# A change to a kernel

A Trainium2 kernel in raw Bass. Each change is traced through the code before it is run; then its result is given, and at the end why.

## The inputs

From the reference program:

~~~python
kernel_name = 'mk_xattn_ffn_d1_seqx_r4_959b85'
~~~

The reference program's inputs, by name, type and shape:

~~~text
x: float32 [4, 512, 256]
ctx_512: float32 [4, 1024, 128]
L0_xattn_Wk: float32 [256, 256]
L0_xattn_bk: float32 [256]
L0_xattn_Wq: float32 [256, 256]
L0_xattn_bq: float32 [256]
L0_xattn_Wv: float32 [256, 256]
L0_xattn_bv: float32 [256]
L0_xattn_Wck: float32 [128, 256]
L0_xattn_bck: float32 [256]
L0_xattn_Wcq: float32 [256, 256]
L0_xattn_bcq: float32 [256]
L0_xattn_Wcv: float32 [128, 256]
L0_xattn_bcv: float32 [256]
L0_xattn_Wp: float32 [256, 256]
L0_xattn_bp: float32 [256]
L0_ffn_router_scale: float32 [256]
L0_ffn_router_w: float32 [256, 8]
L0_ffn_gating_w: float32 [8, 2, 512, 256]
L0_ffn_linear_w: float32 [8, 512, 256]
L0_ffn_per_expert_scale: float32 [8]
~~~

## The kernel

This version passes the check below. Parts that the changes do not touch are left out, as marked.

~~~python
from contextlib import ExitStack
import numpy as np
import concourse.bass as bass
from concourse import mybir
F32 = mybir.dt.float32
BF16 = mybir.dt.bfloat16
I32 = mybir.dt.int32
ACT = mybir.ActivationFunctionType
ALU = mybir.AluOpType
AX = mybir.AxisListType
P = 128
B, T, C = 4, 512, 256
TC, CC = 1024, 128
H = 16
D = C // H
CH = C // P
QT = T // P
KS, KC = T // P, TC // P
GH = 4
NG = B * H // GH
VW = 32
E = 8
NSPLIT = 3
# ... lines 24 to 26 left out
SCALE = float(D) ** -0.5
LN_EPS = 1e-5
RMS_EPS = 1e-6
def reached(eng, sem, count):
    if not (isinstance(count, int) and count <= 0):
        eng.wait_ge(sem, count)
ROOT_STEPS = 6
def root_input(dve, var, eps, root, step, done, scale=1.0):
    dve.wait_ge(step, done)
    dve.tensor_scalar(root[:, 0, :], var, scale, eps, ALU.mult, ALU.add).then_inc(step, 1)
# ... lines 37 to 48 left out
def inverse_root(dve, var, eps, root, out, step, done, root_ready, roots, scale=1.0):
    root_input(dve, var, eps, root, step, done, scale)
    inverse_of_root(dve, root, out, step, done + 1, root_ready, roots)
def reached_apart(eng, sem, count, passed):
    if not (isinstance(count, int) and count <= 0):
        eng.wait_ge(sem, count)
        eng.sem_inc(passed, 1)
STEPS = KS + KC
# ... lines 57 to 61 left out
class Stacks:
    def __init__(self, ctx, nc, slot):
        def sb(name, shape, dt):
            return ctx.enter_context(nc.sbuf_tensor(f"{name}{slot}", shape, dt))
        self.q_self, self.k_self = sb("q_self", [P, GH, T], BF16), sb("k_self", [P, GH, T], BF16)
        self.q_cross, self.k_cross = sb("q_cross", [P, GH, T], BF16), sb("k_cross", [P, GH, TC], BF16)
        self.values = sb("values_in", [P, STEPS, GH * D], F32)
        self.self_loaded = ctx.enter_context(nc.semaphore(f"self_loaded{slot}"))
        self.cross_loaded = ctx.enter_context(nc.semaphore(f"cross_loaded{slot}"))
    def set_ones(self, eng, done, before):
        for i, t in enumerate((self.k_self, self.k_cross)):
            if before + i:
                eng.wait_ge(done, before + i)
            eng.memset(t[PAIR_ROWS:P].rearrange("p j t -> p (j t)").bitcast(F32), PAIR_OF_ONES).then_inc(done, 1)
# ... lines 76 to 83 left out
def load_stack(sp, dst, src, n, parts, loaded):
    rows = src.rearrange("b (g j) d p t -> (b g) p d j t", j=GH)
    for r, p in enumerate(parts):
        sp.dma_start(dst[r * D:(r + 1) * D], rows[n, p]).then_inc(loaded, 16)
LAST_CTX_JOB = ("split", "kc", 1, 1)
JOBS = [("split", "kc", 0, 0), ("turn", 0), ("value", KS + 0), ("turn", 1), ("split", "kc", 1, 0),
        ("split", "q", 0, 0), ("value", KS + 2), ("split", "kc", 0, 1), ("value", KS + 4),
        ("split", "q", 1, 0), ("value", KS + 6), LAST_CTX_JOB,
        ("split", "k", 0, 0), ("value", 0), ("split", "k", 1, 0),
        ("split", "qc", 0, 0), ("value", 2), ("split", "qc", 1, 0)]
MEASURE_JOB, ROOT_JOB, NORM_JOB = ("value", KS + 6), ("split", "k", 0, 0), ("split", "k", 1, 0)
CTX_SPLITS = sum(j[0] == "split" for j in JOBS[:JOBS.index(LAST_CTX_JOB) + 1])
# ... lines 96 to 99 left out
V_RUN = 2
V_RUNS = NV // V_RUN
assert NS % S_PSUM == 0 and NS % PARTS == 0 and NV % V_RUN == 0 and NS % 2 == 0 and NV % V_PSUM == 0
def build_projections(nc, a, scr, first_stacks, ones_set):
    with ExitStack() as ctx:
        def sb(name, shape, dt=F32):
            return ctx.enter_context(nc.sbuf_tensor(name, shape, dt))
        def sem(name):
            return ctx.enter_context(nc.semaphore(name))
# ... lines 109 to 114 left out
        ident = sb("ident_a", [P, P])
# ... lines 116 to 120 left out
        xnT = sb("xnT", [P, CH, T])
        proj = sb("proj", [P, 2, T])
        rest = sb("rest", [P, 2, T])
        parts = sb("parts", [P, PARTS, NSPLIT, T], BF16)
        v_out = sb("v_out", [P, V_RUNS, H // GH, 2 * V_RUN, GH * D])
        ps_split = [ctx.enter_context(nc.psum_tensor(f"ps_split{i}", [P, T], F32)) for i in range(S_PSUM)]
        ps_value = [ctx.enter_context(nc.psum_tensor(f"ps_value{i}", [P, 2, C], F32)) for i in range(V_PSUM)]
        ps_xT = ctx.enter_context(nc.psum_tensor("ps_xT", [P, T], F32))
# ... lines 129 to 140 left out
        block = ctx.enter_context(nc.Block())
        @block.sync
        def _(sp):
# ... lines 144 to 153 left out
            def body(b, last):
# ... lines 155 to 158 left out
                for job in JOBS:
                    if job == LAST_CTX_JOB and not last:
                        sp.wait_ge(split_mm, b * NS + CTX_SPLITS)
                        load_ctx(b + 1)
                    if job[0] == "split":
                        _, dst, m, blk = job
                        reached_apart(sp, part3, b * NS + s + 1 + 2, sp_passed)
                        cols = slice(blk * T, (blk + 1) * T)
# ... lines 167 to 169 left out
                    elif job[0] == "value":
                        v += 1
                        if v % V_RUN == 0:
                            reached_apart(sp, value_copied, b * NV + v + V_PSUM, sp_passed)
                            tiles = slice(job[1] + 2 - 2 * V_RUN, job[1] + 2)
# ... lines 175 to 191 left out
        def _(pool):
# ... lines 193 to 199 left out
            pool.memset(ident[:, :], 0.0).then_inc(ident_ready, 1)
            pool.wait_ge(ident_ready, 1)
            pool.affine_select(out=ident[:, :], in_=ident[:, :], compare_op=ALU.not_equal, fill=1.0,
                               base=0, pattern=[[-1, P]], channel_multiplier=1).then_inc(ident_ready, 1)
            pool.wait_ge(ident_ready, 2)
            first_stacks.set_ones(pool, ones_set, 0)
        @block.scalar
        def _(act):
# ... lines 208 to 212 left out
            def body(b, last):
# ... lines 214 to 217 left out
                for job in JOBS:
                    if job[0] == "turn":
                        c = job[1]
                        act.wait_ge(xT_ready, b * CH + c + 1 + CH)
                        act.activation(xnT[:, c, :], ps_xT[:, :], ACT.Identity).then_inc(xT_copied, 1)
                    if job[0] != "split":
                        continue
                    bias = b_col[job[1]][:, job[2]:job[2] + 1]
# ... lines 226 to 233 left out
                    if job == ROOT_JOB and not last:
# ... lines 235 to 243 left out
        def _(dve):
# ... lines 245 to 264 left out
            def body(b, last):
# ... lines 266 to 269 left out
                s = v = 0
                for job in JOBS:
                    if job[0] == "split":
                        dve.wait_ge(part1, b * NS + s + 1 + S_PSUM)
                        dve.wait_ge(part3, b * NS + s + 1)
                        dve.tensor_tensor(rest[:, s % 2, :], proj[:, s % 2, :], parts[:, s % PARTS, 0, :],
                                          ALU.subtract).then_inc(rest1, 1)
                        if s:
                            third_part(s - 1)
                        s += 1
                    elif job[0] == "value":
                        dve.wait_ge(value_mm, b * NV + v + 1)
                        dve.wait_ge(value_stored[v // V_RUN], b * 16 + 16)
                        bias = b_row["v" if job[1] < KS else "vc"]
                        at = v % V_RUN * 2
                        dve.tensor_tensor(v_out[:, v // V_RUN, :, at:at + 2, :].rearrange("p g k f -> p k g f"),
                                          ps_value[v % V_PSUM][:, :, :].rearrange("p k (g f) -> p k g f", g=H // GH),
                                          bias[:, :].rearrange("p (o g f) -> p o g f", o=1, g=H // GH)
                                          .to_broadcast([P, 2, H // GH, GH * D]), ALU.add)\
                           .then_inc(value_copied, 1)
                        v += 1
                    if job == MEASURE_JOB and not last:
                        measure(b + 1)
                    if job == NORM_JOB and not last:
                        norm(b + 1)
                third_part(NS - 1)
            measure(0)
            norm(0)
            dve.wait_ge(b_loaded, 16 * N_BIASES)
            with dve.Fori(0, B - 1) as b:
                body(b, False)
            body(B - 1, True)
        @block.tensor
        def _(pe):
            pe.sem_inc(xT_ready, CH)
            pe.wait_ge(ident_ready, 2)
            pe.wait_ge(wc_loaded, 16 * len(wc_in))
            with pe.Fori(0, B) as b:
                pe.wait_ge(ctx_loaded, (b + 1) * 16)
                s = v = 0
                for job in JOBS:
                    if job[0] == "turn":
                        c = job[1]
                        if c == 0:
                            pe.wait_ge(xn_ready, b + 1)
                        pe.wait_ge(xT_copied, b * CH + c + 1)
                        for j in range(QT):
                            ins = pe.transpose(ps_xT[:, j * P:(j + 1) * P], xn[:, j, c * P:(c + 1) * P], ident[:, :])
                        ins.then_inc(xT_ready, 1)
                    if job[0] == "split":
                        _, name, m, blk = job
                        pe.wait_ge(part1, b * NS + s + 1)
                        out = ps_split[s % S_PSUM][:, :]
                        if name == "q" and m == 0:
                            pe.wait_ge(w_loaded, 16 * len(w_in))
                            pe.wait_ge(xT_copied, b * CH + CH + 1)
                        if name == "kc":
                            ins = pe.matmul(out, wc_in["kc"][:, m * P:(m + 1) * P], ctx_in[:, blk * T:(blk + 1) * T],
                                            start=True, stop=True)
                        else:
                            for c in range(CH):
                                ins = pe.matmul(out, w_in[name][:, c, m * P:(m + 1) * P], xnT[:, c, :],
                                                start=(c == 0), stop=(c == CH - 1))
                        ins.then_inc(split_mm, 1)
                        s += 1
                    elif job[0] == "value":
                        pe.wait_ge(value_copied, b * NV + v + 1)
                        for j in (job[1], job[1] + 1):
                            out = ps_value[v % V_PSUM][:, j % 2, :]
                            if j >= KS:
                                ins = pe.matmul(out, ctx_in[:, (j - KS) * P:(j - KS + 1) * P], wc_in["vc"][:, :],
                                                start=True, stop=True)
                            else:
                                for c in range(CH):
                                    ins = pe.matmul(out, xnT[:, c, j * P:(j + 1) * P], w_in["v"][:, c, :],
                                                    start=(c == 0), stop=(c == CH - 1))
                        ins.then_inc(value_mm, 1)
                        v += 1
UNITS = 2 * GH * QT
SELF_UNITS = GH * QT
# ... lines 350 to 355 stand in the diff
    return range(SELF_UNITS + 2 * (k - KS), SELF_UNITS + 2 * (k - KS) + 2)
def build_attention(nc, scr, first_stacks, ones_set, y_all, experts):
    with ExitStack() as ctx:
        def sb(name, shape, dt=F32):
            return ctx.enter_context(nc.sbuf_tensor(name, shape, dt))
        def sem(name):
            return ctx.enter_context(nc.semaphore(name))
        stacks = [first_stacks, Stacks(ctx, nc, 1)]
        q_self, k_self = [t.q_self for t in stacks], [t.k_self for t in stacks]
        q_cross, k_cross = [t.q_cross for t in stacks], [t.k_cross for t in stacks]
        self_loaded, cross_loaded = [t.self_loaded for t in stacks], [t.cross_loaded for t in stacks]
        values = [sb(f"values{i}", [P, STEPS, GH * VW]) for i in range(2)]
        ident = sb("ident_b", [P, P])
        ident_h = sb("ident_bh", [P, P], BF16)
        mask_q = sb("mask_q", [P, P], BF16)
        mask_k = sb("mask_k", [P, P], BF16)
        neg_max = [sb(f"neg_max{i}", [P, GH * QT]) for i in range(2)]
        neg_rest = [sb(f"neg_rest{i}", [P, GH * QT]) for i in range(2)]
        neg_parts = [sb(f"neg_parts{i}", [P, NSPLIT, GH * QT], BF16) for i in range(2)]
        shift_rows = [sb(f"shift_rows{i}", [ROWS, P], BF16) for i in range(2)]
        probs = [sb(f"probs{i}", [P, GH, T]) for i in range(2)]
        sums = [sb(f"sums{i}", [P, T]) for i in range(2)]
# ... lines 378 to 387 stand in the diff
        shift_self = [sem(f"shift_self{i}") for i in range(2)]
        shift_cross = [sem(f"shift_cross{i}") for i in range(2)]
        pads_set, values_ready = sem("pads_set"), sem("values_ready")
        scores_ready, probs_ready, summed = sem("scores_ready"), sem("probs_ready"), sem("summed")
        unit_ready, unit_max = sem("unit_ready"), sem("unit_max")
        split_step, neg_split = sem("split_step"), sem("neg_split")
        rows_turned, sums_turned = sem("rows_turned"), sem("sums_turned")
        rows_copied, sums_copied = sem("rows_copied"), sem("sums_copied")
        inv_ready, scaled, y_added = sem("inv_ready"), sem("scaled"), sem("y_added")
        pe_passed, pool_passed, sp_passed = sem("pe_passed_b"), sem("pool_passed_b"), sem("sp_passed_b")
        block = ctx.enter_context(nc.Block())
        def groups(eng, group):
            group(0, 0, 1, False, True)
            with eng.Fori(0, (NG - 2) // 2) as i:
                group(i * 2 + 1, 1, i + 1, True, True)
                group(i * 2 + 2, 0, i + 2, True, True)
            group(NG - 1, 1, NG // 2, True, False)
        @block.sync
        def _(sp):
            stacks[1].load_self(sp, scr, 1)
            stacks[1].load_cross(sp, scr, 1)
            a, w_gate, w_down, experts_loaded = experts
            def load_weights(e, which):
                w, name = ((w_gate, "gating_w"), (w_down, "linear_w"))[which]
                m = w.shape[1] // E
                sp.dma_start(w[:, bass.ds(e * m, m)], a[name][:, bass.ds(e * m, m)]).then_inc(experts_loaded, 16)
            with sp.Fori(0, (NG - 2) // 2) as i:
                for s in range(2):
                    n = i * 2 + s
                    reached_apart(sp, summed, n * STEPS + KS, sp_passed)
                    stacks[s].load_self(sp, scr, n + 2)
                    reached_apart(sp, summed, n * STEPS + STEPS, sp_passed)
                    stacks[s].load_cross(sp, scr, n + 2)
                    load_weights(i, s)
            for which in range(2):
                load_weights(E - 1, which)
        @block.gpsimd
        def _(pool):
            pool.memset(ident[:, :], 0.0).then_inc(split_step, 1)
            pool.memset(ident_h[:, :], 0.0).then_inc(split_step, 1)
            pool.memset(mask_q[:, :], 0.0).then_inc(split_step, 1)
            pool.memset(mask_k[:, :], 0.0).then_inc(split_step, 1)
            pool.wait_ge(split_step, 4)
            for t in (ident, ident_h):
                pool.affine_select(out=t[:, :], in_=t[:, :], compare_op=ALU.not_equal, fill=1.0,
                                   base=0, pattern=[[-1, P]], channel_multiplier=1).then_inc(consts, 1)
            pool.affine_select(out=mask_q[:, :], in_=mask_q[:, :], compare_op=ALU.is_ge, fill=MASKED,
                               base=0, pattern=[[-1, P]], channel_multiplier=1).then_inc(consts, 1)
            pool.affine_select(out=mask_k[:, :], in_=mask_k[:, :], compare_op=ALU.is_ge, fill=MASKED,
                               base=0, pattern=[[1, P]], channel_multiplier=-1).then_inc(consts, 1)
            def split_maxima(kind, n):
                at = (n * 2 + kind) * 3 + 4
                nm, rest, parts = neg_max[kind], neg_rest[kind], neg_parts[kind]
                reached_apart(pool, unit_max, n * UNITS + SELF_UNITS * (kind + 1), pool_passed)
                pool.tensor_copy(parts[:, 0, :], nm[:, :]).then_inc(split_step, 1)
                pool.wait_ge(split_step, at + 1)
                pool.tensor_tensor(rest[:, :], nm[:, :], parts[:, 0, :], ALU.subtract).then_inc(split_step, 1)
                reached_apart(pool, split_step, at + 2, pool_passed)
                pool.tensor_copy(parts[:, 1, :], rest[:, :]).then_inc(split_step, 1)
                pool.wait_ge(split_step, at + 3)
                pool.tensor_tensor(parts[:, 2, :], rest[:, :], parts[:, 1, :], ALU.subtract).then_inc(neg_split, 1)
            def send_rows(kind, n, slot):
                stack = (q_self, q_cross)[kind][slot]
                reached_apart(pool, rows_copied, n * 2 + kind + 1, pool_passed)
                pool.dma_start(stack[PAIR_ROWS:PAIR_ROWS + SHIFT_ROWS].rearrange("p j t -> p (j t)"),
                               shift_rows[kind][:, :]).then_inc((shift_self, shift_cross)[kind][slot], 16)
            def place_values(n, slot, k):
                reached_apart(pool, cross_loaded[slot], k * LOAD_B, pool_passed)
                reached_apart(pool, summed, n * STEPS - STEPS, pool_passed)
                pool.tensor_copy(values[slot][:, :, :].rearrange("p k (j f) -> p (k j) f", j=GH)[:, :, 1:1 + D],
                                 stacks[slot].values[:, :, :].rearrange("p k (j f) -> p (k j) f", j=GH))\
                    .then_inc(values_ready, 1)
            def add_cross(n):
                pool.wait_ge(scaled, n * 2 + 2)
                y = y_all[:, n, :, :]
                pool.tensor_tensor(y, y, y_cross[:, :, :, :].rearrange("p q j d -> p q (j d)"), ALU.add)\
                    .then_inc(y_added, 1)
            def group(n, slot, k, prev, nxt):
                send_rows(1, n, slot)
                if prev:
                    add_cross(n - 1)
                if nxt:
                    split_maxima(0, n + 1)
                    send_rows(0, n + 1, 1 - slot)
                    place_values(n + 1, 1 - slot, k + (slot == 1))
                    split_maxima(1, n + 1)
            for v in values:
                pool.memset(v[:, :, :], 0.0).then_inc(pads_set, 1)
            pool.wait_ge(pads_set, 2)
            for v in values:
                pool.memset(v[:, :, :].rearrange("p k (j f) -> p (k j) f", j=GH)[:, :, 0:1], 1.0).then_inc(pads_set, 1)
            pool.wait_ge(pads_set, 4)
# ... lines 480 to 485 stand in the diff
        @block.scalar
# ... lines 487 to 493 stand in the diff
            def group(n, slot, k, prev, nxt):
                for step in range(STEPS):
                    off = step * P if step < KS else 0
                    reached(act, summed, n * STEPS + step - 1)
# ... lines 498 to 504 stand in the diff
                        if prev:
                            copy_sums(1, n - 1)
                    if step == KS:
                        copy_sums(0, n)
                    if step == KS + 4 and nxt:
                        copy_rows(0, n + 1)
            copy_rows(0, 0)
            groups(act, group)
            copy_sums(1, NG - 1)
        @block.vector
        def _(dve):
            def units(n, us):
                for u in us:
                    h, t = divmod(u % SELF_UNITS, QT)
                    kind = u // SELF_UNITS
                    scores = ps_max[u % 2][:, :] if kind else max_bank(u)[:, 0:(t + 1) * P]
                    dve.wait_ge(unit_ready, n * UNITS + u + 1)
# ... lines 522 to 528 stand in the diff
                dve.wait_ge(inv_ready, n * 2 + kind + 1)
                if kind:
                    reached(dve, y_added, n)
                    out = y_cross[:, :, :, :]
                else:
                    out = y_all[:, n, :, :].rearrange("p q (j d) -> p q j d", j=GH)
                dve.tensor_tensor(out, t[:, :, :, 1:1 + D], v.to_broadcast([P, QT, GH, D]), ALU.mult)\
                   .then_inc(scaled, 1)
            def group(n, slot, k, prev, nxt):
                for step in range(STEPS):
                    if nxt:
                        units(n + 1, units_of_step(step))
                    if step == 1 and prev:
# ... lines 542 to 550 stand in the diff
        def _(pe):
            def unit(n, u, slot):
                h, t = divmod(u % SELF_UNITS, QT)
                q = (q_self, q_cross)[u // SELF_UNITS][slot][0:PAIR_ROWS, h, t * P:(t + 1) * P]
                if u < SELF_UNITS:
                    reached(pe, unit_max, n * UNITS + (u - 3 if u >= MAX_BANKS else u // 2 - 1))
                    out = max_bank(u)
                    pe.matmul(out[:, 0:(t + 1) * P], q, k_self[slot][0:PAIR_ROWS, h, 0:(t + 1) * P],
                              start=True, stop=False)
                    pe.matmul(out[:, t * P:(t + 1) * P], ident_h[:, :], mask_q[:, :],
                              start=False, stop=True).then_inc(unit_ready, 1)
                    return
                before = u - SELF_UNITS
                reached(pe, unit_max, n * UNITS + (u - 1 if before >= 2 else SELF_UNITS - 2 + 2 * before))
                for c in range(TC // T):
# ... lines 566 to 576 stand in the diff
                              start=True, stop=False)
                    ins = pe.matmul(out[:, off:off + P], ident_h[:, :], mask_k[:, :], start=False, stop=True)
                else:
                    off = (step - KS) * P
                    ins = pe.matmul(out[:, :], k_cross[slot][0:last, h, off:off + P], q_cross[slot][0:last, h, :],
                                    start=True, stop=True)
                ins.then_inc(scores_ready, 1)
            def weigh(n, step, slot):
                off = step * P if step < KS else 0
                first = step in (0, KS)
                last = step in (KS - 1, STEPS - 1)
                if first:
                    reached(pe, sums_copied, n * 2 + (1 if step else 0))
                pe.wait_ge(probs_ready, (n * STEPS + step + 1) * GH)
                for h in range(GH):
                    ins = pe.matmul(ps_sum[h * VW:(h + 1) * VW, off:T], values[slot][:, step, h * VW:(h + 1) * VW],
# ... lines 593 to 617 stand in the diff
                    if step == 0:
                        pe.wait_ge(shift_self[slot], k * 16)
                        if nxt:
                            pe.wait_ge(self_loaded[1 - slot], (k + (slot == 1)) * LOAD_A)
                    if step == 1:
                        pe.wait_ge(values_ready, n + 1)
                    if step == KS:
                        pe.wait_ge(shift_cross[slot], k * 16)
                        if nxt:
                            pe.wait_ge(cross_loaded[1 - slot], (k + (slot == 1)) * LOAD_B)
                    if not nxt:
                        fill = ((), (), (), ())
                    elif step < KS:
                        fill = tuple((u,) for u in units_of_step(step))
                    else:
                        u0, u1 = units_of_step(step)
                        fill = ((u0,), (), (u1,), ())
                    for h in range(GH):
                        scores(n, step, h, slot)
                        for u in fill[h]:
                            unit(n + 1, u, 1 - slot)
                        if h == 1 and step:
                            weigh(n, step - 1, slot)
                        elif h == 1 and prev:
                            weigh(n - 1, STEPS - 1, 1 - slot)
                    if step == 0:
                        turn_rows(1, n)
                    elif step == KS + 4 and nxt:
                        turn_rows(0, n + 1)
                    if step == 1 and prev:
# ... lines 648 to 653 stand in the diff
                unit(0, u, 0)
            turn_rows(0, 0)
# ... lines 656 to 662 stand in the diff
TOPK = 2
HID = 512
HC = HID // P
NT = B * T // P
SLOT_TILES = NT * TOPK + E - 1
DUMP = B * T
def build_router_inputs(nc, a, y_all, x2_rows, out_rows, logits):
    with ExitStack() as ctx:
        def sb(name, shape, dt=F32):
            return ctx.enter_context(nc.sbuf_tensor(name, shape, dt))
        def sem(name):
            return ctx.enter_context(nc.semaphore(name))
        wp = sb("wp", [P, CH, C])
        wr = sb("wr", [P, CH, E])
        wr_scaled = sb("wr_scaled", [P, CH, E])
        router_scale = sb("router_scale", [P, CH])
        bp_row = sb("bp_row", [P, C])
        zero_rows = sb("zero_rows", [P, C])
        ident = sb("ident_c", [P, P])
        x1 = sb("x1", [P, NT, C])
        y_in = [sb(f"y_in{i}", [P, QT, C]) for i in range(2)]
        x2 = [sb(f"x2_{i}", [P, QT, C]) for i in range(2)]
        turned = [sb(f"turned{i}", [P, CH, T]) for i in range(2)]
        squares = sb("squares", [P, C])
        stats = sb("stats_c", [P, QT, 6])
        mean_var = sb("mean_var_c", [P, NT, 2])
        square_sum = sb("square_sum", [P, NT])
        rstd = sb("rstd_c", [P, NT])
        rms = sb("rms_c", [P, NT])
        rms_scaled = sb("rms_scaled", [P, NT])
        root = sb("root_c", [P, 3, NT])
        ps_T = [ctx.enter_context(nc.psum_tensor(f"ps_T{i}", [P, T], F32)) for i in range(CH)]
        ps_o = [[ctx.enter_context(nc.psum_tensor(f"ps_proj{s}{i}", [P, 2, C], F32)) for i in range(QT // 2)]
                for s in range(2)]
        ps_l = ctx.enter_context(nc.psum_tensor("ps_logits", [P, NT, E], F32))
        loaded, consts, wr_ready = sem("loaded_c"), sem("consts_c"), sem("wr_ready")
        x_loaded = [sem(f"x_loaded_c{i}") for i in range(2)]
        y_copied, T_ready, T_copied = sem("y_copied"), sem("T_ready"), sem("T_copied")
        products, x_biased, x1_ready = sem("products_c"), sem("x_biased"), sem("x1_ready")
        ln_step, root_ready, x2_ready = sem("ln_step_c"), sem("root_c_ready"), sem("x2_ready")
        squared, logits_ready = sem("squared"), sem("logits_ready")
        x1_stored, spare_stored = sem("x1_stored"), sem("spare_stored")
        x2_stored = [sem(f"x2_stored{i}") for i in range(2)]
        N_LOADS = 4
        ROWS_STEPS = 2 * QT
        sp_passed = sem("sp_passed_c")
        block = ctx.enter_context(nc.Block())
        def batches(eng, body):
            with eng.Fori(0, B // 2) as i:
                for s in range(2):
                    body(i * 2 + s, s, i + 1)
        @block.sync
        def _(sp):
            for b in range(B):
                reached(sp, x_loaded[b % 2], b // 2 * 16)
                sp.dma_start(x1[:, b * QT:(b + 1) * QT, :], a["x"][b].rearrange("(j p) c -> p j c", p=P))\
                  .then_inc(x_loaded[b % 2], 16)
                if b == 0:
                    sp.dma_start(wp[:, :, :], a["Wp"].rearrange("(c p) n -> p c n", p=P)).then_inc(loaded, 16)
                    sp.dma_start(wr[:, :, :], a["router_w"].rearrange("(c p) e -> p c e", p=P)).then_inc(loaded, 16)
                    sp.dma_start(router_scale[:, :], a["router_scale"]).then_inc(loaded, 16)
                    sp.dma_start(bp_row[:, :], a["bp"].rearrange("(o n) -> o n", o=1).to_broadcast([P, C]))\
                      .then_inc(loaded, 16)
            sp.wait_ge(consts, 3)
            for rows in (x2_rows, out_rows):
                sp.dma_start(rows[DUMP:DUMP + P], zero_rows[:, :]).then_inc(spare_stored, 16)
            def store_x1(b, s, k):
                reached_apart(sp, x1_ready, b + 1 + 2, sp_passed)
                sp.dma_start(out_rows[bass.ds(b * T, T)].rearrange("(j p) c -> p j c", p=P),
                             x1[:, bass.ds(b * QT, QT), :]).then_inc(x1_stored, 16)
            def store_x2(b, s, k):
                reached_apart(sp, x2_ready, b + 1, sp_passed)
                sp.dma_start(x2_rows[bass.ds(b * T, T)].rearrange("(j p) c -> p j c", p=P), x2[s][:, :, :])\
                  .then_inc(x2_stored[s], 16)
            batches(sp, store_x1)
            batches(sp, store_x2)
            sp.wait_ge(spare_stored, 16 * 2)
            sp.wait_ge(x1_stored, 16 * B)
            for s in range(2):
                sp.wait_ge(x2_stored[s], 16 * (B // 2 + 1))
        @block.gpsimd
        def _(pool):
            pool.memset(ident[:, :], 0.0).then_inc(consts, 1)
            pool.memset(zero_rows[:, :], 0.0).then_inc(consts, 1)
            pool.wait_ge(consts, 2)
            pool.affine_select(out=ident[:, :], in_=ident[:, :], compare_op=ALU.not_equal, fill=1.0,
                               base=0, pattern=[[-1, P]], channel_multiplier=1).then_inc(consts, 1)
            pool.wait_ge(loaded, 16 * N_LOADS)
            def add_bias(b, s, k):
                pool.wait_ge(x_loaded[s], k * 16)
                rows = x1[:, bass.ds(b * QT, QT), :]
                pool.tensor_tensor(rows, rows, bp_row[:, :].rearrange("p (o c) -> p o c", o=1).to_broadcast([P, QT, C]),
# ... lines 755 to 757 left out
        def _(act):
# ... lines 759 to 764 left out
            with act.Fori(0, B // 2) as i:
                for s in range(2):
                    b = i * 2 + s
                    act.wait_ge(T_ready, b * CH + CH)
                    act.activation(y_in[s][:, :, :].rearrange("p q (g f) -> p g q f", g=H // GH),
                                   y_all[:, bass.ds(b * (H // GH), H // GH), :, :], ACT.Identity).then_inc(y_copied, 1)
# ... lines 771 to 778 left out
        def _(dve):
# ... lines 780 to 787 left out
            def add_and_measure(b, s, k):
                dve.wait_ge(x_biased, b + 1)
                for i in range(QT // 2):
                    dve.wait_ge(products, 2 * b + i + 1 + 4)
                    rows = x1[:, b * QT + 2 * i:b * QT + 2 * i + 2, :]
                    ins = dve.tensor_tensor(rows, ps_o[s][i][:, :, :], rows, ALU.add)
# ... lines 794 to 819 left out
            inverse_root(dve, square_sum[:, :], RMS_EPS, root, rms[:, :], ln_step, B * ROWS_STEPS + ROOT_STEPS,
                         root_ready, 2, scale=1.0 / C)
# ... lines 822 to 828 left out
        def _(pe):
# ... lines 830 to 832 left out
            def turn(src, n):
                for c in range(CH):
                    pe.wait_ge(T_copied, n * CH + c + 1)
                    for j in range(QT):
                        ins = pe.transpose(ps_T[c][:, j * P:(j + 1) * P], src[:, j, c * P:(c + 1) * P], ident[:, :])
# ... lines 838 to 864 left out
def build_routing(nc, a, logits, slot_row, slot_weight, tile_expert):
    with ExitStack() as ctx:
        def sb(name, shape, dt=F32):
            return ctx.enter_context(nc.sbuf_tensor(name, shape, dt))
        def sem(name):
            return ctx.enter_context(nc.semaphore(name))
        top = sb("top", [P, NT])
        shifted = sb("shifted", [P, NT, E])
        probs = sb("probs_d", [P, NT, E])
# ... lines 874 to 888 left out
        before = sb("before", [P, E, E])
# ... lines 890 to 908 left out
        ps_place = ctx.enter_context(nc.psum_tensor("ps_place", [P, NT, E], F32))
        ps_count = ctx.enter_context(nc.psum_tensor("ps_count", [P, NT, E], F32))
        ps_slots = ctx.enter_context(nc.psum_tensor("ps_slots", [P, 2, SLOT_TILES], F32))
        loaded, consts, step = sem("loaded_d"), sem("consts_d"), sem("step_d")
# ... lines 913 to 915 left out
        block = ctx.enter_context(nc.Block())
# ... lines 917 to 921 left out
        def _(pool):
# ... lines 923 to 939 left out
            assert done[0] == N_CONSTS
        @block.scalar
        def _(act):
            act.wait_ge(shifted_ready, 1)
            act.activation(probs[:, :, :], shifted[:, :, :], ACT.Exp).then_inc(exp_ready, 1)
        @block.vector
        def _(dve):
# ... lines 947 to 973 left out
            link(dve.tensor_reduce(total[:, :], probs[:, :, :], AX.X, ALU.add))
            link(dve.reciprocal(total[:, :], total[:, :]))
            link(dve.tensor_tensor(probs[:, :, :], probs[:, :, :], along(total, E), ALU.mult))
            link(dve.tensor_tensor(work[:, :, :], probs[:, :, :], either[:, :, :], ALU.mult))
# ... lines 978 to 981 left out
            link(dve.tensor_tensor(weight_all[:, :, :], probs[:, :, :], along(total, E), ALU.mult))
# ... lines 983 to 997 left out
            for k in range(TOPK):
# ... lines 999 to 1008 left out
                for v, value in enumerate((token, weight[k])):
# ... lines 1010 to 1039 left out
def build_experts(nc, x2_rows, out_rows, slot_row, slot_weight, tile_expert, w_gate, w_down,
                  experts_loaded):
    with ExitStack() as ctx:
        def sb(name, shape, dt=F32):
            return ctx.enter_context(nc.sbuf_tensor(name, shape, dt))
        def sem(name):
            return ctx.enter_context(nc.semaphore(name))
        ident = sb("ident_e", [P, P])
# ... lines 1048 to 1056 left out
        ps_gate = [[ctx.enter_context(nc.psum_tensor(f"ps_gate{i}{j}", [P, HID], F32)) for j in range(2)]
                   for i in range(2)]
        ps_xT = ctx.enter_context(nc.psum_tensor("ps_xT_e", [P, CH, P], F32))
        ps_hT = ctx.enter_context(nc.psum_tensor("ps_hT", [P, HC, P], F32))
        ps_y = [ctx.enter_context(nc.psum_tensor(f"ps_y{i}", [P, C], F32)) for i in range(2)]
# ... lines 1062 to 1069 left out
        block = ctx.enter_context(nc.Block())
        LAST = SLOT_TILES - 1
        assert LAST % 2 == 0
# ... lines 1073 to 1080 left out
        def _(pool):
            pool.memset(ident[:, :], 0.0).then_inc(consts, 1)
            pool.wait_ge(consts, 1)
            pool.affine_select(out=ident[:, :], in_=ident[:, :], compare_op=ALU.not_equal, fill=1.0,
                               base=0, pattern=[[-1, P]], channel_multiplier=1).then_inc(consts, 1)
            pool.wait_ge(consts, 2)
            def gather(t, s, k):
                reached(pool, x_turned, t - 1)
# ... lines 1089 to 1115 left out
        def _(act):
            def tile(t, s, k):
                act.wait_ge(x_turned, t + 1)
                reached(act, gates_ready, (t - 1) * 2)
                act.activation(xT[s][:, :, :], ps_xT[:, :, :], ACT.Copy).then_inc(x_copied, 1)
                act.wait_ge(gates_ready, t * 2 + 1)
                reached(act, hidden_ready, t - 1)
# ... lines 1123 to 1125 left out
        def _(dve):
            def tile(t, s, k):
                dve.wait_ge(gelu_ready, t + 1)
                dve.wait_ge(gates_ready, t * 2 + 2)
                reached(dve, h_turned, t - 1)
# ... lines 1131 to 1133 left out
                reached(dve, down_ready, t - 1)
                dve.tensor_copy(hiddenT[s][:, :, :], ps_hT[:, :, :]).then_inc(h_copied, 1)
                dve.wait_ge(down_ready, t + 1)
                reached(dve, added, t * 16 - 16)
# ... lines 1138 to 1141 left out
        def _(pe):
            def turn_x(t, s, k):
                pe.wait_ge(gathered[s], k * 16)
                reached(pe, x_copied, t)
                for c in range(CH):
                    ins = pe.transpose(ps_xT[:, c, :], x_in[s][:, c * P:(c + 1) * P], ident[:, :])
# ... lines 1148 to 1150 left out
            def gate(t, s, j, e):
                if j == 0:
                    pe.wait_ge(x_copied, t + 1)
                    reached(pe, hidden_ready, t - 1)
# ... lines 1155 to 1159 left out
            def turn_hidden(t, s, k):
                pe.wait_ge(hidden_ready, t + 1)
                reached(pe, h_copied, t)
                for c in range(HC):
                    ins = pe.transpose(ps_hT[:, c, :], hidden[s][:, c * P:(c + 1) * P], ident[:, :])
                ins.then_inc(h_turned, 1)
            def down(t, s, e):
                pe.wait_ge(h_copied, t + 1)
                reached(pe, y_ready, t - 1)
# ... lines 1169 to 1198 left out
def build_program(nc, a, out_rows):
    scr = {n: nc.dram_tensor(f"scr_{n}", [B, H, D, NSPLIT, TC if n == "kc" else T], BF16).ap()
           for n in ("q", "k", "qc", "kc")}
    scr["v"] = nc.dram_tensor("scr_v", [B, H // GH, P, STEPS, GH * D], F32).ap()
    x2_rows = nc.dram_tensor("x2_rows", [DUMP + P, C], F32).ap()
    with ExitStack() as ctx:
        def sb(name, shape, dt=F32):
            return ctx.enter_context(nc.sbuf_tensor(name, shape, dt))
        y_all = sb("y_all", [P, NG, QT, GH * D])
# ... lines 1208 to 1213 left out
        experts_loaded = ctx.enter_context(nc.semaphore("experts_loaded"))
        first_stacks = Stacks(ctx, nc, 0)
        ones_set = ctx.enter_context(nc.semaphore("ones_set"))
        build_projections(nc, a, scr, first_stacks, ones_set)
        build_attention(nc, scr, first_stacks, ones_set, y_all, (a, w_gate, w_down, experts_loaded))
# ... lines 1219 to 1222 left out
def kernel(**inputs):
# ... lines 1224 to 1226 left out
    def columns(v):
        return v.reshape(-1, P).T
# ... lines 1229 to 1237 left out
    for name, v in laid.items():
        v = np.ascontiguousarray(v)
        arrays[f"in_{name}"] = v
        args[name] = nc.dram_tensor(f"in_{name}", v.shape, mybir.dt.from_np(v.dtype), kind="ExternalInput").ap()
    out = nc.dram_tensor("out_rows", [DUMP + P, C], F32, kind="ExternalOutput").ap()
    build_program(nc, args, out)
    r = run_bass_kernel_spmd(nc, [arrays], core_ids=[0])
    return r.results[0]["out_rows"][:DUMP].reshape(B, T, C)
~~~

## The check

Each version is built for the chip and then run in the instruction-level simulator with its race detector on. The run must end, and the outputs must be finite and agree with the reference within bounds. A version can fail by a data race, a semaphore race, a deadlock, NaN or inf, wrong values, a read of memory that it has not written, or a refusal by the build. The simulator fills memory that was never written with NaN and refuses most reads of bytes that still belong to an earlier tile. The race detector takes semaphore waits and drains, with what follows from them, as order. Queue order serves between TensorE's matmuls and transposes, except in the row-tile case below; on another engine it does not order a compute instruction's write after an earlier compute instruction's read, whatever the distance. It also counts as data races, when nothing orders them, two engines on one PSUM bank and 32-partition quadrant, reads included; two matmuls from different row tiles of one tiling mode into one bank and quadrant; and two Pool instructions in which different Q7 cores both read or both write the same 16 partitions, the cores being counted from each operand's start partition. A wait on an engine's compute instruction covers its earlier compute instructions. Most reads of SBUF or PSUM bytes last written under another tensor's name are refused, padding included.

## Change 1, to the kernel above

~~~diff
--- before.py
+++ after.py
@@ -350,6 +350,14 @@
 MAX_BANKS = 4
 assert E == (NG - 2) // 2 + 1
 ROWS = NSPLIT * GH * QT
+BANKS = 3
+BANK_JOBS = []
+for _step in range(STEPS):
+    BANK_JOBS += [("score", _step * GH + h) for h in range(GH)]
+    BANK_JOBS += {0: [("rows", 1)], 1: [("sums", 1)], KS + 2: [("sums", 0)], KS + 4: [("rows", 0)]}.get(_step, [])
+assert len(BANK_JOBS) % BANKS == 1
+BANK_OF = {job: i % BANKS for i, job in enumerate(BANK_JOBS)}
+BANK_OF[BANK_JOBS[-1]] = 1
 def units_of_step(k):
     if k < KS:
         return range(GH * k, GH * k + GH)
@@ -378,10 +386,12 @@
         inv = [sb(f"inv{i}", [P, GH * QT]) for i in range(2)]
         y_cross = sb("y_cross", [P, QT, GH, D])
         ps_max = [ctx.enter_context(nc.psum_tensor(f"ps_max{i}", [P, TC], F32)) for i in range(2)]
-        ps_score = [ctx.enter_context(nc.psum_tensor(f"ps_score{i}", [P, T], F32)) for i in range(2)]
+        ps_turn = [ctx.enter_context(nc.psum_tensor(f"ps_turn{i}", [P, T], F32)) for i in range(BANKS)]
         ps_sum = ctx.enter_context(nc.psum_tensor("ps_sum", [P, T], F32))
-        ps_turn = ctx.enter_context(nc.psum_tensor("ps_turn", [P, T], F32))
-        turn_h = ps_turn[:, :].bitcast(BF16)
+        def bank(job):
+            return ps_turn[BANK_OF[job]]
+        def rows_bank(kind):
+            return bank(("rows", kind))[:, :].bitcast(BF16)[0:ROWS, 0:P]
         def max_bank(u):
             return ps_max[u % MAX_BANKS // 2][:, u % 2 * T:(u % 2 + 1) * T]
         consts = sem("consts_b")
@@ -480,6 +490,9 @@
             split_maxima(0, 0)
             send_rows(0, 0, 0)
             place_values(0, 0, 1)
+            pool.wait_ge(values_ready, 1)
+            stacks[1].set_ones(pool, ones_set, 2)
+            pool.wait_ge(ones_set, 4)
             split_maxima(1, 0)
             groups(pool, group)
             add_cross(NG - 1)
@@ -487,7 +500,7 @@
         def _(act):
             def copy_rows(kind, n):
                 act.wait_ge(rows_turned, n * 2 + kind + 1)
-                act.activation(shift_rows[kind][:, :], turn_h[0:ROWS, 0:P], ACT.Copy).then_inc(rows_copied, 1)
+                act.activation(shift_rows[kind][:, :], rows_bank(kind), ACT.Copy).then_inc(rows_copied, 1)
             def copy_sums(kind, n):
                 act.wait_ge(summed, n * STEPS + (STEPS if kind else KS))
                 act.activation(sums[kind][:, :], ps_sum[:, :], ACT.Copy).then_inc(sums_copied, 1)
@@ -498,7 +511,8 @@
                     for h in range(GH):
                         g = (n * STEPS + step) * GH + h
                         act.wait_ge(scores_ready, g + 1)
-                        act.activation(probs[step % 2][:, h, off:T], ps_score[h % 2][:, off:T], ACT.Exp, scale=SCALE)\
+                        act.activation(probs[step % 2][:, h, off:T], bank(("score", step * GH + h))[:, off:T], ACT.Exp,
+                                       scale=SCALE)\
                            .then_inc(probs_ready, 1)
                     if step == 0:
                         copy_rows(1, n)
@@ -522,7 +536,7 @@
                     dve.tensor_reduce(neg_max[kind][:, h * QT + t:h * QT + t + 1], scores,
                                       AX.X, ALU.max, negate=True).then_inc(unit_max, 1)
             def normalise(kind, n):
-                t = ps_turn[:, :].rearrange("p (q j f) -> p q j f", q=QT, j=GH)
+                t = bank(("sums", kind))[:, :].rearrange("p (q j f) -> p q j f", q=QT, j=GH)
                 v = inv[kind][:, :].rearrange("p (q j f) -> p q j f", q=QT, j=GH)
                 dve.wait_ge(sums_turned, n * 2 + kind + 1)
                 dve.reciprocal(v, t[:, :, :, 0:1]).then_inc(inv_ready, 1)
@@ -542,9 +556,7 @@
                         normalise(1, n - 1)
                     if step == KS + 2:
                         normalise(0, n)
-            units(0, range(SELF_UNITS))
-            stacks[1].set_ones(dve, ones_set, 2)
-            units(0, range(SELF_UNITS, UNITS))
+            units(0, range(UNITS))
             groups(dve, group)
             normalise(1, NG - 1)
         @block.tensor
@@ -566,11 +578,22 @@
                     ins = pe.matmul(ps_max[u % 2][:, c * T:(c + 1) * T], q,
                                     k_cross[slot][0:PAIR_ROWS, h, c * T:(c + 1) * T], start=True, stop=True)
                 ins.then_inc(unit_ready, 1)
+            def take_bank(job, n):
+                at = BANK_JOBS.index(job)
+                back = next(d for d in range(1, len(BANK_JOBS)) if BANK_OF[BANK_JOBS[at - d]] == BANK_OF[job])
+                kind, which = BANK_JOBS[at - back]
+                m = n if back <= at else n - 1
+                if kind == "score":
+                    reached(pe, probs_ready, m * STEPS * GH + which + 1)
+                elif kind == "rows":
+                    if which or not (isinstance(m, int) and m == NG - 1):
+                        reached(pe, rows_copied, m * 2 + (2 if which else 3))
+                else:
+                    reached(pe, scaled, m * 2 + (0 if which else 1))
+                return bank(job)
             def scores(n, step, h, slot):
-                g = (n * STEPS + step) * GH + h
-                reached(pe, probs_ready, g - 1)
                 last = PAIR_ROWS + SHIFT_ROWS
-                out = ps_score[h % 2]
+                out = take_bank(("score", step * GH + h), n)
                 if step < KS:
                     off = step * P
                     pe.matmul(out[:, off:T], k_self[slot][0:last, h, off:off + P], q_self[slot][0:last, h, off:T],
@@ -593,25 +616,16 @@
                                     probs[step % 2][:, h, off:T], start=first, stop=last, tile_position=(0, h * VW))
                 ins.then_inc(summed, 1)
             def turn_rows(kind, n):
-                if kind:
-                    pe.wait_ge(rows_copied, n * 2 + 1)
-                else:
-                    reached(pe, scaled, n * 2 - 1)
+                if not (isinstance(n, int) and n + kind == 0):
+                    take_bank(("rows", kind), n if kind else n - 1)
                 reached_apart(pe, neg_split, n * 2 + kind + 1, pe_passed)
-                pe.transpose(turn_h[0:ROWS, 0:P], neg_parts[kind][:, :, :].rearrange("p s j -> p (s j)"),
+                pe.transpose(rows_bank(kind), neg_parts[kind][:, :, :].rearrange("p s j -> p (s j)"),
                              ident_h[:, :]).then_inc(rows_turned, 1)
             def turn_sums(kind, n):
-                if kind:
-                    if not (isinstance(n, int) and n == NG - 1):
-                        pe.wait_ge(rows_copied, n * 2 + 4)
-                    else:
-                        pe.wait_ge(scaled, n * 2 + 1)
-                else:
-                    pe.wait_ge(rows_copied, n * 2 + 2)
-                    reached(pe, scaled, n * 2)
+                out = take_bank(("sums", kind), n + 1 if kind else n)
                 pe.wait_ge(sums_copied, n * 2 + kind + 1)
                 for t in range(QT):
-                    ins = pe.transpose(ps_turn[:, t * P:(t + 1) * P], sums[kind][:, t * P:(t + 1) * P], ident[:, :])
+                    ins = pe.transpose(out[:, t * P:(t + 1) * P], sums[kind][:, t * P:(t + 1) * P], ident[:, :])
                 ins.then_inc(sums_turned, 1)
             def group(n, slot, k, prev, nxt):
                 for step in range(STEPS):
@@ -648,6 +662,8 @@
                         turn_sums(1, n - 1)
                     if step == KS + 2:
                         turn_sums(0, n)
+                if not prev:
+                    pe.wait_ge(ones_set, 4)
             pe.wait_ge(consts, 4)
             pe.wait_ge(self_loaded[0], LOAD_A)
             for u in range(SELF_UNITS):
@@ -656,7 +672,7 @@
             pe.wait_ge(cross_loaded[0], LOAD_B)
             for u in range(SELF_UNITS, UNITS):
                 unit(0, u, 0)
-            pe.wait_ge(ones_set, 4)
+            pe.wait_ge(ones_set, 2)
             groups(pe, group)
             weigh(NG - 1, STEPS - 1, (NG - 1) % 2)
             turn_sums(1, NG - 1)
~~~

### Trace

1. The diff, in order.
- Constants hunk: adds `BANKS = 3`, `BANK_JOBS`, `BANK_OF`, and moves the last job to bank 1.
- PSUM hunk: `ps_score` (2 banks) and `ps_turn` (1) become three `ps_turn{i}`; helpers `bank` and `rows_bank` appear.
- Pool prologue: `stacks[1].set_ones` arrives with waits on `values_ready` and `ones_set`.
- ACT: `copy_rows` and the Exp read their bank through the table.
- DVE: `normalise` reads `bank(("sums", kind))`; `set_ones` leaves DVE.
- PE: `take_bank` replaces the waits in `scores`, `turn_rows` and `turn_sums`.
- PE: `ones_set` is waited at 2 before the groups, and at 4 at the end of the group without `prev`.

2. The table. `STEPS` = 12 and `GH` = 4, so there are 48 scores and 4 turns: 52 jobs, and 52 % 3 = 1 satisfies the assert. Indices: step 0 is 0-3, rows1 4, step 1 5-8, sums1 9, step 2 10-13, step 6 26-29, sums0 30, step 7 31-34, step 8 35-38, rows0 39, step 9 40-43, step 11 48-51. Index 51 gets bank 1. The PE group issues `turn_rows(1, n)` after step 0, `turn_sums(1, n-1)` after step 1, `turn_sums(0, n)` after step 6 and `turn_rows(0, n+1)` after step 8, which matches the table.

3. PSUM space: `ps_max` is 2 × 4 KiB = 4 banks, `ps_turn` 3, `ps_sum` 1. That makes exactly the 8 banks the Trainium skill gives per partition.

4. Pool `set_ones`: are the memsets ordered on Pool? The first waits `ones_set >= 2`, which the projections' Pool calls reach; the second waits 3; then `pool.wait_ge(ones_set, 4)`. `pool.wait_ge(values_ready, 1)` precedes them, so neighbouring Pool instructions are separated by completions. The PE reads slot 1's ones rows only in scores of group 1, after the wait for 4 at the end of group 0; units read only `0:PAIR_ROWS`. Slot 0's ones are covered by the wait for 2. This is in order.

5. Bank reuse around the wrap. Index 0 looks back to index 48 (back = 4, `m = n - 1`, which = 44), index 1 to 51 (which 47), index 2 to 50 (which 46). In group 0 these counts are negative and skipped. Does index 0 of group 0 then overwrite bank 0 while `copy_rows(0, 0)` still reads it, rows0 being index 39 and so bank 0? Before step 0's scores stands `pe.wait_ge(shift_self[slot], k * 16)`; that DMA follows Pool's wait on `rows_copied`, so the ACT read has ended.

6. Skipped jobs. In group 0 sums1 is not issued, and index 12 waits `scaled >= 0`, which is nothing. Is index 6's Exp done? Index 11 has already waited on index 8, `probs_ready >= 8`, and ACT's Exp for index 6 is increment 6. In group 15 rows0 is not issued and index 42 skips its wait; index 41 has waited on index 38, later than index 36. Both are covered.

7. Turn reuse in a middle group n. Rows1 (index 4, bank 1) waits Exp which 1; index 7 waits `rows_copied >= 2n + 2`. Sums0 (index 30) is followed by index 33, waiting `scaled >= 2n + 1`. Rows0 is followed by index 42, waiting `2n + 3`, the copy of rows 0 of n+1. Sums1 is followed by index 12, waiting `scaled >= 2n`, which `normalise(1, n - 1)` supplies. Each names the last reader. Each wait comes after the work it needs has been issued: for index 33, DVE normalises at step 6, and its units there were fed by the PE at step 6. No cycle appears inside the loop.

8. ACT's probability buffers: step s waits `summed >= 12n + s - 1`, supplied by the weigh the PE issues at step s-1 after head 1. The PE is never behind a bank that depends on that Exp in reverse. Operands are legal: ACT and DVE read PSUM, and the bf16 transpose writes 128 contiguous columns through a bitcast from a bank's start.

9. The tail of the PE program. After `groups(pe, group)` come `weigh(NG - 1, STEPS - 1, ...)` and `turn_sums(1, NG - 1)`. With `NG` = 16, `out = take_bank(("sums", kind), n + 1 if kind else n)` calls `take_bank(("sums", 1), 16)`. There `at` = 9; the look-back meets index 8 (bank 2), 7 (bank 1) and 6 (bank 0), so `back` = 3. Since 3 <= 9, `m = n` = 16. Index 6 is `("score", 5)`, so the line is `reached(pe, probs_ready, m * STEPS * GH + which + 1)` = 16 × 48 + 6 = 774.

10. Can `probs_ready` reach 774? Its increments are the Exp's `.then_inc(probs_ready, 1)`: 16 groups × 12 × 4 = 768. The last `weigh` waits (15 × 12 + 12) × 4 = 768, so the count carries no offset. There is no group 16, and ACT's only work after its groups is `copy_sums(1, NG - 1)`. The score branch has no guard for the missing group; the rows branch has one for `m == NG - 1`. The removed code treated this tail apart with `pe.wait_ge(scaled, n * 2 + 1)`. So the PE waits for ever at 774, and DVE's `normalise(1, NG - 1)` waits on `sums_turned`, Pool's last `add_cross` on `scaled`.

11. Does anything fail before the tail? Steps 4 to 8 leave no unordered pair on the three banks, the ones rows or the sums. Loop trips with symbolic n never reach `m` = 16: the last loop group is n = 14, and group 15 asks at most for its own scores.

12. Weighing: the wait for 774 increments when only 768 exist does not depend on the schedule and is met at the end of attention. No earlier race was found. The forecast is a hang.

Verdict before the run: it deadlocks (chance of passing: 3 in 100).

### Result

The version deadlocked.

~~~text
DeadlockException: Deadlock detected!
simulate(): machine quiescent with 7 timeline(s) still parked — deadlock:
  The program has branches, so an instruction said to be still to come may never run.
  Core 0: PE is stuck at I-4275 (EventSemaphore, just before kernel.py:628): probs_ready (Sem142) is 768 and must be >= 774. Everything found on this core that adds to it has run; ACT I-2165 (Activation, kernel.py:514) is the last in program order.
  Core 0: DVE is stuck at I-2631 (Reciprocal, kernel.py:542): sums_turned (Sem149) is 31 and must be >= 32. PE I-4279 (Matmult, kernel.py:628) would add 1, but comes 4 instructions after I-4275, where PE is stuck.
  Core 0: SP is stuck at I-4292 (EventSemaphore, just before kernel.py:734): barrier_Pool_Activation_PE_DVE_SP_release (Sem97) is 0 and must be >= 1. PL I-4295 (EventSemaphore, just before kernel.py:761) would add 4, but comes 4 instructions after I-1376, where PL is stuck; 3 more instructions would add to it.
  Core 0: ACT is stuck at I-4286 (EventSemaphore, just after kernel.py:506): barrier_Pool_Activation_PE_DVE_SP_release (Sem97) is 0 and must be >= 1. PL I-4295 (EventSemaphore, just before kernel.py:761) would add 4, but comes 4 instructions after I-1376, where PL is stuck; 3 more instructions would add to it.
  Core 0: PL is stuck at I-1376 (TensorTensor, kernel.py:473): scaled (Sem153) is 31 and must be >= 32. DVE I-2634 (TensorTensor, kernel.py:549) would add 1, but comes 2 instructions after I-2631, where DVE is stuck.
~~~

## Trying a fix

Steps 9 and 10 found this fault. PE at I-4275 must see `probs_ready` at 774 and has 768; line 628 is likely the transpose of the last `turn_sums`. DVE at `sums_turned` 31 of 32 and Pool at `scaled` 31 of 32 follow. The repair must name bank 0's true last reader, `score` 44 of group 15, count 765; 768 includes it.

~~~diff
--- before.py
+++ after.py
@@ -585,5 +585,8 @@
                 m = n if back <= at else n - 1
                 if kind == "score":
-                    reached(pe, probs_ready, m * STEPS * GH + which + 1)
+                    done = m * STEPS * GH + which + 1
+                    if isinstance(m, int) and m == NG:
+                        done = NG * STEPS * GH
+                    reached(pe, probs_ready, done)
                 elif kind == "rows":
                     if which or not (isinstance(m, int) and m == NG - 1):
~~~

The tail now waits for 768, a count that the message shows as reached and that covers every Exp. The sums of kind 0 left bank 0 before index 33 of group 15, which waited `scaled` at 31, so the transposes have no reader left to meet. Other calls keep their counts. The tail's last normalisation and the later phases have not yet run with this change, so a hidden fault or wrong values remain possible, though the table's order argues against it. Chance of passing: 90 in 100.

The patched version passed the check.

The run confirms that 768 frees the PE, and the check found no later fault; the patched version was not run on a chip. The patch cures the fault. The last `weigh` has already waited for 768, so the new wait adds no order, and the three-bank rotation is kept whole. So the repair need not name bank 0's last reader, as the try said it must: the tail could also be mended in `turn_sums`, by taking `bank(("sums", kind))` without a look-back in that one call.

## Why change 1 failed

A wait above the total of all increments never ends; the rule comes from the code and the message. Before the change the tail had its own wait, `scaled` at `n * 2 + 1`, which the first normalisation of the last group supplies. A chip would hang too; the Trainium skill's page on debugging hangs lists unsatisfiable semaphore waits as a cause.

The trace in hindsight. Steps 9 and 10 decided it, with the right cause and arithmetic.

Step 4 is false in "only in scores of group 1": slot 1 serves every odd group, 1 to 15; group 1 is merely the first, so the wait still covers it.

Step 5 is false in "In group 0 these counts are negative": index 1 asks for -48 + 47 + 1 = 0. The counts for indices 0 and 2 are -3 and -1. All three are skipped.

The table in step 2 and the skipped jobs in step 6 recount correctly. The patched version's pass supports, under the checker, the order that steps 4 to 8 conclude, not the two sentences named above; it settles nothing about the chip.

To carry over. When per-job waits are replaced by a function that looks back through a cyclic job table, work out its semaphore count for the calls outside the loop, especially one naming a group after the last, and compare it with the total of increments.
